# A change to a kernel

A Trainium2 kernel in raw Bass. Each change is traced through the code before it is run; then its result is given, and at the end why.

## The inputs

From the reference program:

~~~python
kernel_name = 'mk_adaln_d2_jaxref_r8_4f40ed'
~~~

The reference program's inputs, by name, type and shape:

~~~text
L0_attn_x: float32 [16, 512, 128]
L0_attn_w_attn: float32 [128, 384]
L0_attn_w_proj: float32 [128, 128]
L0_ffn_W_r: float32 [128, 128]
L0_ffn_W_k: float32 [128, 128]
L0_ffn_W_v: float32 [128, 128]
L0_ffn_mu_r: float32 [128]
L0_ffn_mu_k: float32 [128]
L0_c: float32 [16, 128]
L0_wmod: float32 [128, 768]
L1_attn_Wq: float32 [128, 128]
L1_attn_Wk: float32 [128, 128]
L1_attn_Wv: float32 [128, 128]
L1_attn_Wg: float32 [128, 128]
L1_attn_Wo: float32 [128, 128]
L1_attn_gn_w: float32 [128]
L1_attn_gn_b: float32 [128]
L1_ffn_Wqkv: float32 [384, 128]
L1_ffn_bqkv: float32 [384]
L1_ffn_Wo: float32 [128, 128]
L1_ffn_bo: float32 [128]
L1_ffn_g1: float32 [128]
L1_ffn_be1: float32 [128]
L1_ffn_g2: float32 [128]
L1_ffn_be2: float32 [128]
L1_ffn_Wg: float32 [8, 128]
L1_ffn_W1: float32 [8, 128, 512]
L1_ffn_b1: float32 [8, 512]
L1_ffn_W2: float32 [8, 512, 128]
L1_ffn_b2: float32 [8, 128]
L1_c: float32 [16, 128]
L1_wmod: float32 [128, 768]
~~~

## The kernel

This version passes the check below. Parts that the changes do not touch are left out, as marked.

~~~python
from contextlib import ExitStack
import concourse.bass as bass
from concourse import mybir
F32 = mybir.dt.float32
I32 = mybir.dt.int32
U32 = mybir.dt.uint32
ALU = mybir.AluOpType
ACT = mybir.ActivationFunctionType
AX = mybir.AxisListType
B, T, C = 16, 512, 128
P = 128
TPB = T // P
NT = B * TPB
H, D = 16, 8
EPS = 1e-5
EPS_DEN = 1e-6
GATE_MIN = 0.25
FH, FD = 4, 32
E, DF = 8, 512
FC = DF // P
SLOTS = 71
CAP = B * T + P
TO, RS, MR, XO, GO = P, P + 1, P + 2, P + 3, 2 * P + 3
ROW = 3 * P + 3
NEG = -2.0 ** 100
PE_ = P + E
# ... lines 27 to 30 left out
def wait(e, sem, value):
    if isinstance(value, int) and value <= 0:
        return
    e.wait_ge(sem, value)
def prologue(nc, A, K):
    with ExitStack() as ctx:
        sb = lambda n, s, d=F32: ctx.enter_context(nc.sbuf_tensor(n, s, d))
        sem = lambda n: ctx.enter_context(nc.semaphore(n))
        ps = [ctx.enter_context(nc.psum_tensor(f"p0_{i}", [P, 512], F32)) for i in range(8)]
# ... lines 40 to 64 left out
        def diagonals(e, g, done):
            if g >= 2:
                e.wait_ge(wg_ps, g - 1)
            e.tensor_tensor(diag[:, g % 2, :, :], K.ident[:, :].unsqueeze(1).to_broadcast([P, 4, P]),
                            gates[:, g // 4, 4 * (g % 4):4 * (g % 4) + 4].unsqueeze(2).to_broadcast([P, 4, P]),
                            ALU.mult).then_inc(done, 1)
        with nc.Block() as block:
            @block.sync
            def _(sp):
                sp.dma_start(craw[0:16, :], A["L0_c"]).then_inc(s_c, 16)
                sp.dma_start(craw[16:32, :], A["L1_c"]).then_inc(s_c, 16)
                sp.dma_start(K.ident[:, :], A["k_ident"]).then_inc(ident_in, 16)
                for l in range(2):
                    sp.dma_start(wmod[l][:, :], A[f"L{l}_wmod"]).then_inc(s_mod, 16)
                for g in range(4):
                    sp.dma_start(K.X[:, 16 * g:16 * g + 16, :],
                                 A["L0_attn_x"].rearrange("b (t p) f -> p (b t) f", p=P)[:, 16 * g:16 * g + 16, :])\
                      .then_inc(K.x_in[g], 16)
                sp.wait_ge(s_v, 10 * 16)
                sp.wait_ge(s_tab, 3 * 16)
            @block.scalar
            def _(act):
                weights = [(raw[:, i, :], w) for i, w in enumerate(raws)]
                weights += [(raw8[:, :], A["L1_ffn_Wg"]), (K.wo1[:, :], A["L1_attn_Wo"]), (K.cmat[:, :], A["k_centre"])]
                for to, w in weights[0:8]:
                    act.dma_start(to, w).then_inc(s_w, 16)
                act.wait_ge(csT, 1)
                act.activation(sc[:, :], ps[0][:, 0:32], ACT.Silu).then_inc(silu_done, 1)
                for to, w in weights[8:]:
                    act.dma_start(to, w).then_inc(s_w, 16)
                act.dma_start(K.wqkv0[:, :], A["L0_attn_w_attn"]).then_inc(s_tab, 16)
                act.dma_start(K.utri[:, :], A["k_utri"]).then_inc(s_tab, 16)
                act.dma_start(K.blk[:, :, :], A["k_blk"].rearrange("p (h j) -> p h j", h=H)).then_inc(s_tab, 16)
                vecs = [A["L0_ffn_mu_r"], A["L0_ffn_mu_k"], A["L1_attn_gn_w"], A["L1_attn_gn_b"],
                        A["L1_ffn_bqkv"][0:P], A["L1_ffn_bqkv"][P:2 * P], A["L1_ffn_bqkv"][2 * P:3 * P], A["L1_ffn_g1"], A["L1_ffn_be1"]]
                for i, v in enumerate(vecs):
                    act.dma_start(K.cols[:, i:i + 1], col(v)).then_inc(s_v, 16)
                act.dma_start(bo_row[:, :], row(A["L1_ffn_bo"]).to_broadcast([P, P])).then_inc(s_v, 16)
                for g in range(3):
                    n = min(4, 11 - 4 * g)
                    act.wait_ge(wt_ps, g + 1)
                    act.activation(K.W[:, 4 * g:4 * g + n, :].rearrange("p a b -> p (a b)"), ps[2 + g][:, 0:n * P],
                                   ACT.Copy).then_inc(wt_done, 1)
                act.wait_ge(wt_ps, 4)
                act.activation(K.wg8[:, :], ps[5][:, 0:E], ACT.Copy).then_inc(wt_done, 1)
                for g in range(12):
                    act.wait_ge(wg_ps, g + 1)
                    act.activation(K.wgate[:, g // 4, 4 * (g % 4):4 * (g % 4) + 4, :].rearrange("p a b -> p (a b)"),
                                   ps[6 + g % 2][:, :], ACT.Copy).then_inc(wg_done, 1)
            @block.tensor
            def _(pe):
                pe.wait_ge(s_c, 32)
                pe.wait_ge(ident_in, 16)
                pe.transpose(ps[0][:, 0:32], craw[:, :], K.ident[0:32, 0:32]).then_inc(csT, 1)
                pe.wait_ge(silu_done, 1)
                pe.wait_ge(s_mod, 32)
                kinds = [(0, 0), (0, 1), (0, 3), (0, 4), (1, 0), (1, 1), (0, 2), (0, 5), (1, 2)]
                for i, (l, k) in enumerate(kinds):
                    mm = pe.matmul(ps[1][:, 16 * i:16 * i + 16], wmod[l][:, k * P:(k + 1) * P],
                                   sc[:, 16 * l:16 * l + 16], start=True, stop=True)
                mm.then_inc(mod_ps, 1)
                pe.wait_ge(crep, 1)
                pe.matmul(ps[0][:, 0:3 * P], sc_rep[:, :, :].rearrange("p a b -> p (a b)"),
                          wmod[1][:, 3 * P:6 * P], start=True, stop=True).then_inc(tab_ps, 1)
                pe.wait_ge(s_w, 15 * 16)
                for i in range(11):
                    o = ps[2 + i // 4][:, (i % 4) * P:(i % 4 + 1) * P]
                    if i == W_V1:
                        mm = pe.matmul(o, raw[:, i, :], K.cmat[:, :], start=True, stop=True)
                    else:
                        mm = pe.transpose(o, raw[:, i, :], K.ident[:, :])
                    if i % 4 == 3 or i == 10:
                        mm.then_inc(wt_ps, 1)
                pe.transpose(ps[5][:, 0:E], raw8[:, :], K.ident[0:E, 0:E]).then_inc(wt_ps, 1)
                pe.wait_ge(wt_done, 4)
                lhs = [K.W[:, W_PROJT, :], raw[:, 11, :], K.wo1[:, :]]
                for g in range(12):
                    if g == 0:
                        pe.wait_ge(diag_vec, 1)
                    else:
                        pe.wait_ge(diag_pool, g)
                    if g >= 2:
                        pe.wait_ge(wg_done, g - 1)
                    for j in range(4):
                        mm = pe.matmul(ps[6 + g % 2][:, j * P:(j + 1) * P], lhs[g // 4], diag[:, g % 2, j, :],
                                       start=True, stop=True)
                    mm.then_inc(wg_ps, 1)
                pe.wait_ge(vrep, 1)
                pe.matmul(ps[5][:, P:2 * P], bv_rep[:, :], K.W[:, W_FO, :], start=True, stop=True).then_inc(bo_ps, 1)
            @block.gpsimd
            def _(pool):
                pool.memset(K.eps[:, :], EPS).then_inc(zset, 1)
                pool.memset(K.kx[:, :, :, :], 0.0).then_inc(zset, 1)
                pool.memset(K.ax[:, :, :, :], 0.0).then_inc(zset, 1)
                pool.wait_ge(diag_vec, 1)
                for g in range(1, 12):
                    diagonals(pool, g, diag_pool)
            @block.vector
            def _(v):
                count = [0]
                def link(ins):
                    count[0] += 1
                    ins.then_inc(chain, 1)
                    v.wait_ge(chain, count[0])
                def clamp(out, x, tmp):
                    link(v.scalar_tensor_tensor(out=tmp[0], in0=x, scalar=-1.0, in1=x, op0=ALU.mult, op1=ALU.max))
                    link(v.tensor_scalar(tmp[1], x, 0.0, 2.0, ALU.is_ge, ALU.mult))
                    link(v.tensor_scalar(tmp[0], tmp[0], GATE_MIN, None, ALU.max))
                    link(v.scalar_tensor_tensor(out=out, in0=tmp[1], scalar=-1.0, in1=tmp[0],
                                                op0=ALU.add, op1=ALU.mult))
                def x_stats(n):
                    if n % 16 == 0:
                        v.wait_ge(K.x_in[n // 16], 16)
                    tile_stats(v, K, K.X, n, stats)
                v.wait_ge(silu_done, 1)
                v.tensor_copy(sc_rep[:, :, :], sc[:, 16:32].unsqueeze(1).to_broadcast([P, 8, 16])).then_inc(crep, 1)
                v.wait_ge(mod_ps, 1)
                link(v.tensor_copy(cg[2][:, :], ps[1][:, 96:144]))
                v.tensor_copy(K.mod[:, :, :].rearrange("p k b -> p (k b)"), ps[1][:, 0:96]).then_inc(mod_done, 1)
                clamp(gates[:, :, :].rearrange("p k b -> p (k b)"), cg[2][:, :], [cg[0][:, :], cg[1][:, :]])
                diagonals(v, 0, diag_vec)
                v.wait_ge(mod_done, 1)
                for k in (CA0, CB0, CA1):
                    link(v.tensor_scalar(K.mod[:, k, :], K.mod[:, k, :], 1.0, None, ALU.add))
                for n in range(32):
                    x_stats(n)
                v.wait_ge(s_v, 10 * 16)
                v.tensor_copy(bv_rep[:, :], K.cols[:, BV:BV + 1].to_broadcast([P, P])).then_inc(vrep, 1)
                for n in range(32, 48):
                    x_stats(n)
                v.wait_ge(tab_ps, 1)
                link(v.tensor_copy(K.tab[:, 0, :], ps[0][:, 0:P]))
                link(v.tensor_scalar(K.tab[:, 1, :], ps[0][:, P:2 * P], 1.0, None, ALU.add))
                link(v.tensor_copy(ct[2][:, :], ps[0][:, 2 * P:3 * P]))
                clamp(K.tab[:, 2, :], ct[2][:, :], [ct[0][:, :], ct[1][:, :]])
                for n in range(48, NT):
                    x_stats(n)
                v.wait_ge(bo_ps, 1)
                link(v.tensor_tensor(K.bo[:, :], ps[5][:, P:2 * P], bo_row[:, :], ALU.add))
def finish_stats_vector(v, K, var_ready, std_ready, rstd_ready, part=0, n=slice(0, NT)):
    mean0, m20, mean1, m21 = (K.bn[:, n, i] for i in (1, 2, 4, 5))
    v.tensor_tensor(K.diff[:, n], mean0, mean1, ALU.subtract).then_inc(var_ready, 1)
    v.tensor_tensor(K.var[:, n], m20, m21, ALU.add).then_inc(var_ready, 1)
    v.wait_ge(var_ready, 5 * part + 2)
    v.scalar_tensor_tensor(out=K.std[:, n], in0=K.diff[:, n], scalar=P / 4.0, in1=K.diff[:, n],
                           op0=ALU.mult, op1=ALU.mult).then_inc(var_ready, 1)
    v.wait_ge(var_ready, 5 * part + 3)
    v.tensor_tensor(K.var[:, n], K.var[:, n], K.std[:, n], ALU.add).then_inc(var_ready, 1)
    v.tensor_tensor(K.diff[:, n], mean0, mean1, ALU.add).then_inc(var_ready, 1)
    v.wait_ge(std_ready, part + 1)
    v.reciprocal(K.rstd[:, n], K.std[:, n]).then_inc(rstd_ready, 1)
    v.wait_ge(rstd_ready, 2 * part + 1)
    v.wait_ge(var_ready, 5 * part + 5)
    v.scalar_tensor_tensor(out=K.nmr[:, n], in0=K.diff[:, n], scalar=-0.5, in1=K.rstd[:, n],
                           op0=ALU.mult, op1=ALU.mult).then_inc(rstd_ready, 1)
def finish_stats_scalar(act, K, var_ready, std_ready, rstd_ready, part=0, n=slice(0, NT)):
    act.wait_ge(var_ready, 5 * part + 4)
    act.activation(K.std[:, n], K.var[:, n], ACT.Sqrt, bias=K.eps[:, 0:1], scale=1.0 / P).then_inc(std_ready, 1)
    act.wait_ge(rstd_ready, 2 * part + 2)
def tile_stats(v, K, x, n, done):
    v.bn_stats(K.bn[:, ds(n, 1), :].rearrange("p a f -> p (a f)"), x[:, ds(n, 1), :].rearrange("p a f -> p (a f)"))\
     .then_inc(done, 1)
def attention(nc, A, K, layer):
    J = 9 if layer == 0 else 8
    SC = D * J
    heads = [(0, 6), (6, 11), (11, 16)]
    sh, scl = (SA0, CA0) if layer == 0 else (SA1, CA1)
    with ExitStack() as ctx:
        sb = lambda n, s, d=F32: ctx.enter_context(nc.sbuf_tensor(f"a{layer}_{n}", s, d))
        sem = lambda n: ctx.enter_context(nc.semaphore(f"a{layer}_{n}"))
        pb = lambda n: ctx.enter_context(nc.psum_tensor(f"a{layer}_{n}", [P, 512], F32))
        pS = [pb(f"pS{c}") for c in range(3)]
        pR, pT, pQ, pI, pO = pb("pR"), pb("pT"), pb("pQ"), pb("pI"), pb("pO")
        xn = sb("xn", [P, TPB, P])
        hT = sb("hT", [P, TPB * P])
        qk = sb("qk", [P, TPB, 2 * P])
        vv = sb("vv", [P, TPB, H, J])
        kv = sb("kv", [P, 2, H, J, D])
        tt = sb("tt", [P, 2, H, J, D + 1])
        R = sb("R", [P, H, J])
        qT = sb("qT", [P, P])
        nd = sb("nd", [P, 2, H, J])
        rec = pO[:, 256:256 + H]
        y = sb("y", [P, P])
        yT = sb("yT", [P, P])
        if layer == 0:
            ea = sb("ea", [P, 2, 2 * P])
            eb = sb("eb", [P, 2, 2 * P])
            den = pO[:, 256 + H:256 + 2 * H]
            wqkv = K.wqkv0[:, :]
        else:
            ra = sb("ra", [P, 2, 2 * P])
            rb = sb("rb", [P, 2, 2 * P])
            gate = sb("gate", [P, 2 * T])
            sq = sb("sq", [P, P])
            vs = sb("vs", [P, H])
            sd = sb("sd", [P, H])
            yaff = sb("yaff", [P, P])
            wqkv = K.W[:, W_Q1:W_V1 + 1, :].rearrange("p a b -> p (a b)")
        var_ready, std_ready, rstd_ready = sem("var"), sem("std"), sem("rstd")
        half_done, tab_in = sem("half_done"), sem("tab_in")
        xn_ready, xn_T, hT_ready = sem("xn_ready"), sem("xn_T"), sem("hT_ready")
        qkv_ps, v_ready, e_ready, qk_ready = sem("qkv_ps"), sem("v_ready"), sem("e_ready"), sem("qk_ready")
        ones_set, relu_done = sem("ones_set"), sem("relu_done")
        gate_ps, gate_ready, rope_read, rope_b = sem("gate_ps"), sem("gate_ready"), sem("rope_read"), sem("rope_b")
        kv_ready, u_done, t_done, red_done = sem("kv_ready"), sem("u_done"), sem("t_done"), sem("red_done")
        p_done, r_ready, q_T, qT_ready = sem("p_done"), sem("r_ready"), sem("q_T"), sem("qT_ready")
        inter_ps, inter_ready = sem("inter_ps"), sem("inter_ready")
        den_done, rec_done, y_ready, y_T, yT_ready = (sem("den_done"), sem("rec_done"), sem("y_ready"),
                                                      sem("y_T"), sem("yT_ready"))
        aff_done, sq_done, var_done, sd_done = sem("aff_done"), sem("sq_done"), sem("var_done"), sem("sd_done")
        proj_ps, x_done, bn_done, x_out = sem("proj_ps"), sem("x_done"), sem("bn_done"), sem("x_out")
        gw_ready, x_back = sem("gw_ready"), sem("x_back")
        YT = P + H * J
        yT_read = yT_ready if layer == 0 else aff_done
        qk_free = qk_ready if layer == 0 else rope_read
        def tile(t, n):
            return t[:, ds(n, 1), :].rearrange("p a f -> p (a f)")
        def column(t, n):
            return t[:, ds(n, 1)]
        def near(b, t, d):
            if isinstance(b, int) and not 0 <= 4 * b + t + d < NT:
                return None
            return b + (t + d) // 4, (t + d) % 4
        def act_normalise(act, b, t):
            wait(act, xn_T, 4 * b - 3 + t)
            act.activation(xn[:, t, :], tile(K.X, 4 * b + t), ACT.Identity, bias=column(K.nmr, 4 * b + t),
                           scale=column(K.rstd, 4 * b + t)).then_inc(xn_ready, 1)
# ... lines 293 to 305 left out
        def bank_of(b, t, start):
            return (pQ, pO, pI, pR)[t] if start else pQ
# ... lines 308 to 355 left out
        def pool_rope(pool, b, t):
            m = 4 * b + t
            pool.wait_ge(rope_read, m + 1)
            pool.wait_ge(rope_b, 2 * m + 2)
            slot_free(pool, b, t)
            pool.tensor_tensor(qk[:, t, :], ra[:, t % 2, :], rb[:, t % 2, :], ALU.add).then_inc(qk_ready, 1)
# ... lines 362 to 506 left out
        def pe_gate(pe, b):
            pe.wait_ge(hT_ready, b + 1)
            pe.matmul(pT[:, :], K.W[:, W_G1, :], hT[:, :], start=True, stop=True).then_inc(gate_ps, 1)
# ... lines 510 to 588 left out
        with nc.Block() as block:
            @block.tensor
            def _(pe):
                pe_transpose_x(pe, 0)
                for t in range(TPB):
                    pe_qkv(pe, 0, t, start=True)
                if layer == 1:
                    pe_gate(pe, 0)
                pe_states(pe, 0, 0)
                pe_transpose_x(pe, 1)
                pe.wait_ge(v_ready, 4)
                pe.wait_ge(qk_free, 4)
                pe_batch(pe, 0, first=True)
                with pe.Fori(1, B - 2) as b:
                    pe_batch(pe, b)
                pe_batch(pe, B - 2)
                pe_batch(pe, B - 1, last=True)
                pe_project(pe, B - 1, 1)
                pe_transpose_y(pe, B - 1, 2)
                pe_project(pe, B - 1, 2)
                pe_transpose_y(pe, B - 1, 3)
                pe_project(pe, B - 1, 3)
            @block.scalar
            def _(act):
                finish_stats_scalar(act, K, var_ready, std_ready, rstd_ready)
                act.wait_ge(ones_set, 1)
                for t in range(TPB):
                    act_normalise(act, 0, t)
                act_modulate(act, 0)
                for t in range(TPB):
                    act_qkv(act, 0, t, start=True)
                for t in range(TPB):
                    act_normalise(act, 1, t)
                if layer == 1:
                    act_gate(act, 0, 0)
                act_batch(act, 0, 0)
                with act.Fori(0, B // 2 - 2) as i:
                    act_batch(act, 2 * i + 1, 1)
                    act_batch(act, 2 * i + 2, 0)
                act_batch(act, B - 3, 1)
                act_batch(act, B - 2, 0, more=False)
                act_batch(act, B - 1, 1, last=True, more=False)
                if layer == 1:
                    act_square(act, B - 1, 3)
                act_yT(act, B - 1, 2)
                if layer == 1:
                    act_sd(act, B - 1, 3)
                act_yT(act, B - 1, 3)
                if layer == 1:
                    finish_stats_scalar(act, K, var_ready, std_ready, rstd_ready, 1, slice(0, 8))
            @block.vector
            def _(v):
                v.memset(vv[:, :, :, :], 1.0).then_inc(ones_set, 1)
                finish_stats_vector(v, K, var_ready, std_ready, rstd_ready)
                for t in range(TPB):
                    vec_qk(v, 0, t, start=True)
                vec_batch(v, 0)
                with v.Fori(1, B - 1) as b:
                    vec_batch(v, b)
                vec_batch(v, B - 1, last=True)
                vec_sum(v, B - 1, 3)
                if layer == 1:
                    vec_var(v, NT - 1)
                vec_residual(v, B - 1, 1)
                if layer == 0:
                    vec_den(v, NT - 1, 3)
                vec_rec(v, NT - 1)
                vec_y(v, NT - 1, 3)
                for t in (2, 3):
                    vec_residual(v, B - 1, t)
                v.wait_ge(x_done, NT)
                if layer == 1:
                    v.wait_ge(x_back, 4 * 16)
                    for n in range(8):
                        tile_stats(v, K, K.X, n, bn_done)
                    v.wait_ge(bn_done, 8)
                    finish_stats_vector(v, K, var_ready, std_ready, rstd_ready, 1, slice(0, 8))
                if layer == 0:
                    for n in range(NT - 4, NT):
                        tile_stats(v, K, K.X, n, bn_done)
            @block.gpsimd
            def _(pool):
                if layer == 1:
                    pool.tensor_tensor(K.gw[:, :], K.rows[:, 2, :], K.tab[:, 2, :], ALU.mult).then_inc(gw_ready, 1)
                    for t in range(3):
                        pool_rope(pool, 0, t)
                pool_kv(pool, 0, 0)
                pool_batch(pool, 0, 0)
                with pool.Fori(0, B // 2 - 1) as i:
                    pool_batch(pool, 2 * i + 1, 1)
                    pool_batch(pool, 2 * i + 2, 0)
                pool_batch(pool, B - 1, 1, last=True)
                if layer == 1:
                    for t in (1, 2, 3):
                        pool_gate(pool, B - 1, t, 1)
            @block.sync
            def _(sp):
                if layer == 0:
                    row = lambda v: v.rearrange("(a n) -> a n", a=1)
                    sp.dma_start(K.rope_c[:, :, :], A["k_rope_c"].rearrange("(t p) n -> p t n", p=P)).then_inc(tab_in, 16)
                    sp.dma_start(K.rope_s[:, :, :], A["k_rope_s"].rearrange("(t p) n -> p t n", p=P)).then_inc(tab_in, 16)
                    sp.dma_start(K.mask[:, :], A["k_mask"]).then_inc(tab_in, 16)
                    for i, v in enumerate(("g1", "be1", "g2", "be2")):
                        sp.dma_start(K.rows[:, i, :], row(A["L1_ffn_" + v]).to_broadcast([P, P])).then_inc(tab_in, 16)
                    sp.dma_start(K.w1[:, :, 0:DF], A["L1_ffn_W1"].rearrange("e d f -> d e f")).then_inc(tab_in, 16)
                    sp.dma_start(K.w2[:, :, :, :], A["L1_ffn_W2"].rearrange("e (c p) f -> p e c f", p=P)).then_inc(tab_in, 16)
                    sp.dma_start(K.w1[:, :, DF + FC:], A["L1_ffn_b2"].rearrange("(a e) f -> a e f", a=1)
                                 .to_broadcast([P, E, P])).then_inc(tab_in, 16)
                    sp.wait_ge(tab_in, 10 * 16)
                if layer == 1:
                    by_batch = A["xs"].rearrange("(t p b) f -> b p t f", p=P, t=TPB)
                    by_group = A["xs"].rearrange("(g n p) f -> g p n f", p=P, n=4)
                    with sp.Fori(0, B - 1) as b:
                        sp.wait_ge(x_done, 4 * b + 4)
                        sp.dma_start(by_batch[ds(b, 1), :, :, :].rearrange("o p t f -> (o p) t f"),
                                     K.X[:, ds(4 * b, 4), :]).then_inc(x_out, 16)
                    for t in range(TPB):
                        sp.wait_ge(x_done, 4 * (B - 1) + t + 1)
                        sp.dma_start(by_batch[B - 1, :, t, :], K.X[:, 4 * (B - 1) + t, :]).then_inc(x_out, 16)
                        if t == 0:
                            sp.wait_ge(x_out, 16 * B)
                            for g in range(4):
                                sp.dma_start(K.X[:, 4 * g:4 * g + 4, :], by_group[g]).then_inc(x_back, 16)
                    sp.wait_ge(x_out, 16 * (B + 3))
                    sp.wait_ge(x_back, 4 * 16)
                    sp.wait_ge(gw_ready, 1)
def token_shift_ffn(nc, A, K):
    with ExitStack() as ctx:
        sb = lambda n, s, d=F32: ctx.enter_context(nc.sbuf_tensor(f"f_{n}", s, d))
        sem = lambda n: ctx.enter_context(nc.semaphore(f"f_{n}"))
        pb = lambda n: [ctx.enter_context(nc.psum_tensor(f"f_{n}{i}", [P, 512], F32)) for i in range(2)]
        pT, pK, pR, pV = pb("pT"), pb("pK"), pb("pR"), pb("pV")
        xn = sb("xn", [P, TPB, P])
        h = sb("h", [P, 2, T + 1])
        d, xr, xk, kr, ka, sg, vm = (sb(n, [P, 2, T]) for n in ("d", "xr", "xk", "kr", "ka", "sg", "vm"))
        var_ready, std_ready, rstd_ready = sem("var"), sem("std"), sem("rstd")
        xn_ready, xn_T, h_ready, col_zero = sem("xn_ready"), sem("xn_T"), sem("h_ready"), sem("col_zero")
        d_ready, xr_ready, xk_ready = sem("d_ready"), sem("xr_ready"), sem("xk_ready")
        k_ps, r_ps, v_ps = sem("k_ps"), sem("r_ps"), sem("v_ps")
        kr_ready, ka_ready, sg_ready, vm_ready = sem("kr_ready"), sem("ka_ready"), sem("sg_ready"), sem("vm_ready")
        x_done, bn_done, b2_done = sem("x_done"), sem("bn_done"), sem("b2_done")
        mean, be1, b1_raw, wg1 = sb("mean", [P, P]), sb("be1", [P, P]), sb("b1_raw", [E * FC, P]), sb("wg1", [P, E])
# ... lines 731 to 800 left out
        def vec_stats(v, b):
            for t in range(TPB):
                tile_stats(v, K, K.X, 4 * b + t, bn_done)
# ... lines 804 to 847 left out
        def pe_router(pe):
            pe.wait_ge(prep_done, 9)
            pe.matmul(router_o, wo_t[:, :], K.wv[:, P:], start=True, stop=True).then_inc(router_ps, 1)
# ... lines 851 to 855 left out
        def there(b):
            return not isinstance(b, int) or 0 <= b < B
        def pe_step(pe, s, p):
            if there(s - 1):
# ... lines 860 to 884 left out
        def pool_step(pool, s, p):
            if there(s + 1):
                pool_diff(pool, s + 1, 1 - p)
        def run(e, step, between=None):
            step(e, 0, 0)
            if between:
                between(e)
            step(e, 1, 1)
            with e.Fori(1, B // 2 - 2) as i:
                step(e, 2 * i, 0)
                step(e, 2 * i + 1, 1)
            for s in range(B - 4, B + 1):
                step(e, s, s % 2)
        with nc.Block() as block:
            @block.tensor
            def _(pe):
                pe_rows(pe)
                pe_h(pe, 0, 0)
                pe_columns(pe)
                pe_h(pe, 1, 1)
                run(pe, pe_step, between=pe_router)
            @block.scalar
            def _(act):
                finish_stats_scalar(act, K, var_ready, std_ready, rstd_ready)
                act_normalise(act, 0)
                act_h(act, 0, 0)
                act_normalise(act, 1)
                act_h(act, 1, 1)
                act_normalise(act, 2)
                run(act, act_step)
            @block.vector
            def _(v):
                v.memset(h[:, :, 0:1], 0.0).then_inc(col_zero, 1)
                finish_stats_vector(v, K, var_ready, std_ready, rstd_ready)
                vec_rows(v)
                vec_mix(v, 0, 0)
                vec_columns(v)
                run(v, vec_step, between=vec_router)
                v.wait_ge(x_done, B)
                vec_stats(v, B - 1)
            @block.gpsimd
            def _(pool):
                pool.tensor_copy(be1[:, :], K.cols[:, BE1:BE1 + 1].to_broadcast([P, P])).then_inc(prep_set, 1)
                pool.tensor_scalar(wg1[:, :], K.wg8[:, :], K.cols[:, G1:G1 + 1], None, ALU.mult).then_inc(prep_set, 1)
                b2 = K.w1[:, :, DF + FC:]
                pool.wait_ge(rstd_ready, 2)
                pool.tensor_tensor(b2, b2, K.rows[:, 1, :].unsqueeze(1).to_broadcast([P, E, P]), ALU.add).then_inc(b2_done, 1)
                pool.tensor_tensor(K.tab[:, 0, :], K.tab[:, 0, :], K.bo[:, :], ALU.add).then_inc(b2_done, 1)
                pool.wait_ge(col_zero, 1)
                pool_diff(pool, 0, 0)
                run(pool, pool_step)
            @block.sync
            def _(sp):
                sp.dma_start(mean[:, :], A["k_mean"]).then_inc(prep_in, 16)
                sp.dma_start(b1_raw[:, :], A["L1_ffn_b1"].rearrange("e (c p) -> (e c) p", p=P)).then_inc(prep_in, 16)
                sp.wait_ge(prep_in, 2 * 16)
def attend_and_route(nc, A, K, slot_row, expert):
    G = NT // 4
    UG, RG, VG = 7, 6, 5
    with ExitStack() as ctx:
        sb = lambda n, s, d=F32: ctx.enter_context(nc.sbuf_tensor(f"m_{n}", s, d))
        sem = lambda n: ctx.enter_context(nc.semaphore(f"m_{n}"))
        pb = lambda n: ctx.enter_context(nc.psum_tensor(f"m_{n}", [P, 512], F32))
        pT, pq, pk, pS, pO = (pb(n) for n in ("pT", "pq", "pk", "pS", "pO"))
        rows_ps = ctx.enter_context(nc.psum_tensor("m_rows_ps", [P, 3 * 512], F32))
        four = lambda at: rows_ps[:, at:at + 4 * PE_].rearrange("p (t f) -> p t f", f=PE_)
        pv, pU = four(512 - 3 * PE_), four(1024 - PE_)
        pos, sums = rows_ps[:, 0:8 * E].rearrange("p (e n) -> p e n", e=E), rows_ps[:, 8 * E:9 * E]
        rc, lg, first = pS[:, 0:16], pS[:, 64:64 + 8 * E].rearrange("p (n e) -> p n e", e=E), pS[:, 128:136]
        unit = lambda g: g // 2 if g < G - 2 else g - G // 2 + 1
        groups = lambda r: [2 * r, 2 * r + 1] if r < G // 2 - 1 else [r + G // 2 - 1]
        tiles = lambda r: 4 * len(groups(r))
        span = lambda r, n: slice(4 * (groups(r)[0] % n), 4 * (groups(r)[0] % n) + tiles(r))
        xn = sb("xn", [P, 4, P])
        U, S = sb("U", [P, 4 * UG, P]), sb("S", [P, 4 * RG, ROW])
        hT, qT = sb("hT", [P, 4 * P]), sb("qT", [P, 2, 4 * P])
        kc, kx = sb("kc", [P, 2, 4 * P]), K.kx
        v_ = sb("v", [P, VG, 4, PE_])
        sm, ex, pn = (sb(n, [P, 16, 32]) for n in ("sm", "ex", "pn"))
        mx, sm_sum = sb("mx", [P, 16]), sb("sum", [P, 16])
        mask = sb("mask", [2, P + 32], mybir.dt.bfloat16)
        pc, ax = sb("pc", [P, 2, 16, 32]), K.ax
        oT = sb("oT", [P, 4 * P])
        x_in = [sem(f"x_in{g}") for g in range(G)]
        stats, var_ready, std_ready, rstd_ready = sem("stats"), sem("var"), sem("std"), sem("rstd")
        xn_ready, h1_ready, h_ready = sem("xn_ready"), sem("h1_ready"), sem("h_ready")
        h_T, hT_ready, q_ps, k_ps, v_ps = sem("h_T"), sem("hT_ready"), sem("q_ps"), sem("k_ps"), sem("v_ps")
        q_ready, kc_ready, v_ready = sem("q_ready"), sem("kc_ready"), sem("v_ready")
        kx_in, ax_in = [sem(f"kx_in{i}") for i in range(2)], [sem(f"ax_in{i}") for i in range(2)]
        s_ps, mx_ready, sm_ready, ex_ready = sem("s_ps"), sem("mx_ready"), sem("sm_ready"), sem("ex_ready")
        sum_ready, rc_ready, pn_ready, pc_ready = sem("sum_ready"), sem("rc_ready"), sem("pn_ready"), sem("pc_ready")
        o_ps, oT_ready, w_ps, u_ready, bn_done = sem("o_ps"), sem("oT_ready"), sem("w_ps"), sem("u_ready"), sem("bn_done")
        gate_done, xb_ready, mask_ready, lg_ready = sem("gate_done"), sem("xb_ready"), sem("mask_ready"), sem("lg_ready")
        before, ones, steps = (sb(n, [P, P]) for n in ("before", "ones", "steps"))
        tie, caps, ids = sb("tie", [P, E]), sb("caps", [P, E]), sb("ids", [P, NT])
        c8, ubn = K.c8, sb("ubn", [P, 4, 6])
        uln, umv, pick, raw = sb("uln", [P, 8]), sb("umv", [P, 16, 2]), sb("pick", [P, 8, E]), sb("raw", [P, 16, E])
        gb = sb("gb", [P, P])
        best, posf = sb("best", [P, 8]), sb("posf", [P, 8])
        hot, upto, reset = (sb(n, [P, E, 9]) for n in ("hot", "upto", "reset"))
        dest = sb("dest", [P, 2, 8], U32)
        filled, count_, fill, ends, spare = (K.X[:, 7, E * i:E * i + E] for i in range(5))
        fill_i, fill_t, pad_at = (sb(n, [P, E], I32) for n in ("fill_i", "fill_t", "pad_at"))
        beyond = K.X[:, 0:5, :].rearrange("p a f -> p (a f)")[:, 0:SLOTS * E].rearrange("p (j e) -> p j e", e=E)
        pad = K.X[:, 8:12, :].rearrange("p a f -> p (a f)")[:, 0:ROW]
        expf, jump = K.X[:, 5, 0:SLOTS], K.X[:, 6, 0:SLOTS]
        scaled = sem("scaled")
        tab_in = sem("tab_in")
        ln_ready, uln_ready = sem("ln"), sem("uln")
        chain, hot_ready, pos_ps, pos_read, dest_ready = (sem("chain"), sem("hot_ready"), sem("pos_ps"), sem("pos_read"),
                                                          sem("dest_ready"))
        var_done, place_done, rstd_done, mr_done, sum_ps = (sem("var_done"), sem("place_done"), sem("rstd_done"),
                                                            sem("mr_done"), sem("sum_ps"))
        ones_set, pads_out, pads_ready = sem("ones_set"), sem("pads_out"), sem("pads_ready")
        gate_in = [sem(f"gate_in{i}") for i in range(RG)]
        xb_in, rows_out = [sem(f"xb_in{i}") for i in range(RG)], [sem(f"rows_out{i}") for i in range(RG)]
        flat = lambda t: t[:, :, :].rearrange("p a b -> p (a b)")
# ... lines 1002 to 1007 left out
        PARTS = {-4: (0, 2, 4), -3: (1, 4, 6), -1: (2, 6, 10), 3: (3, 10, 16)}
# ... lines 1009 to 1041 left out
        def pool_h(pool, g):
            pool.wait_ge(h1_ready, g + 1)
            pool.tensor_tensor(U[:, held(g), :], U[:, held(g), :], over(K.tab[:, 0, :]), ALU.add).then_inc(h_ready, 1)
# ... lines 1045 to 1109 left out
        def vec_max(v, g):
            v.wait_ge(s_ps, g + 1)
            v.tensor_reduce(mx[:, :], pS[:, :].rearrange("p (a s) -> p a s", s=32), AX.X, ALU.max).then_inc(mx_ready, 1)
# ... lines 1113 to 1245 left out
        def write_pad(q, e):
            at = q.value_load(pad_at[0:1, e:e + 1], min_val=0, max_val=E * CAP - P)
            q.dma_start(A["ys"][ds(at, P), :], pad).then_inc(pads_out, 16)
# ... lines 1249 to 1261 left out
        def act_scale_w1(act, e):
            act.activation(K.w1[:, e, 0:DF], K.w1[:, e, 0:DF], ACT.Identity, scale=K.cols[:, G1:G1 + 1]).then_inc(scaled, 1)
        def there(g):
            return 0 <= g < G
# ... lines 1266 to 1281 left out
        def act_step(act, s):
# ... lines 1283 to 1289 left out
            if there(s + 2):
                act_v(act, s + 2)
            if s == G - 1 or s == G:
                act_rstd(act, s - 9)
            if there(s - 1):
# ... lines 1295 to 1316 left out
        def vec_step(v, s, link):
# ... lines 1318 to 1339 left out
            if s in PARTS:
                vec_x_offset(v, *part_of(s))
            if s == G or s == G + 1:
                vec_dest(v, link, s - 10)
            if G - 1 <= s <= G + 1:
# ... lines 1345 to 1375 left out
        def even(g):
            return there(g) and g % 2 == 0
        def run(e, step, before={}):
            for s in range(-4, G + 5):
                if s in before:
                    before[s]()
                step(e, s)
        with nc.Block() as block:
            @block.sync
            def _(sp):
                xs = A["xs"].rearrange("(g n p) f -> g p n f", p=P, n=4)
                for g in range(4, G):
                    sp.dma_start(K.X[:, 4 * g:4 * g + 4, :], xs[g]).then_inc(x_in[g], 16)
                sp.dma_start(before[:, :], A["k_before"]).then_inc(tab_in, 16)
                sp.dma_start(caps[:, :], A["k_caps"]).then_inc(tab_in, 16)
                sp.dma_start(steps[:, :], A["k_steps"]).then_inc(tab_in, 16)
                sp.dma_start(tie[:, :], A["k_tie"]).then_inc(tab_in, 16)
                sp.dma_start(ids[:, :], A["k_ids"]).then_inc(tab_in, 16)
                def sp_xb(sp, g):
                    sp.wait_ge(xb_ready, g + 1)
                    if g >= RG:
                        sp.wait_ge(rows_out[g % RG], 64 * (g // RG))
                    sp.dma_start(S[:, ring(g), XO:GO], K.X[:, 4 * g:4 * g + 4, :]).then_inc(xb_in[g % RG], 16)
                def sp_step(sp, s):
                    if there(s + 2):
                        sp_kx(sp, s + 2)
                    if there(s - 2):
                        sp_xb(sp, s - 2)
                    if there(s):
                        sp_ax(sp, s)
                run(sp, sp_step)
                sp.wait_ge(pads_ready, 3)
                for e in range(0, E, 2):
                    write_pad(sp, e)
                sp.wait_ge(pads_out, 16 * (E + SLOTS - NT))
                sp.wait_ge(tab_in, 5 * 16)
            @block.tensor
            def _(pe):
                run(pe, pe_step)
                pe.wait_ge(pos_read, 9)
                pe.matmul(sums, ones[:, :], upto[:, :, 8], start=True, stop=True).then_inc(sum_ps, 1)
            @block.scalar
            def _(act):
                act.preload_act_table_set("natural_log_exp_and_others")
                run(act, act_step)
                act.wait_ge(pads_ready, 3)
                for e in range(1, E, 2):
                    write_pad(act, e)
            @block.vector
            def _(v):
                count = [0]
                def link(ins):
                    count[0] += 1
                    ins.then_inc(chain, 1)
                    v.wait_ge(chain, count[0])
                v.tensor_tensor(gb[:, :], K.rows[:, 3, :], K.tab[:, 2, :], ALU.mult).then_inc(gate_done, 1)
                def set_tables():
                    v.wait_ge(tab_in, 5 * 16)
                    link(v.memset(reset[:, :, :], 1.0))
                    link(v.memset(reset[:, :, 0:1], 0.0))
                    link(v.tensor_copy(hot[:, :, 0], caps[:, :]))
                def after_step(k):
                    for g in range(3):
                        v.wait_ge(xb_in[g], 16)
                    v.memset(pad, 0.0).then_inc(pads_ready, 1)
                    v.wait_ge(pads_ready, 1)
                    v.memset(pad[:, TO:TO + 1], float(B * T)).then_inc(pads_ready, 1)
                run(v, lambda v, s: vec_step(v, s, link),
                    before={0: set_tables, 12: lambda: after_step(12)})
                v.wait_ge(sum_ps, 1)
                link(v.tensor_copy(filled, sums))
                v.tensor_copy(pad_at[:, :], filled).then_inc(pads_ready, 1)
                link(v.scalar_tensor_tensor(out=count_, in0=caps[:, :], scalar=-float(P), in1=filled,
                                            op0=ALU.mult, op1=ALU.add))
                link(v.tensor_scalar(fill_i[:, :], count_, float(P - 1), None, ALU.add))
                link(v.tensor_scalar(fill_t[:, :], fill_i[:, :], 7, 7, ALU.logical_shift_right, ALU.logical_shift_left))
                link(v.tensor_copy(fill, fill_t[:, :]))
                link(v.tensor_tensor_scan(ends, ones[:, 0:E], fill, 0.0, ALU.mult, ALU.add))
                link(v.tensor_scalar(spare, fill, -1.0, float(CAP), ALU.mult, ALU.add))
                link(v.tensor_tensor(beyond, ends.unsqueeze(1).to_broadcast([P, SLOTS, E]),
                                     steps[:, 0:SLOTS].unsqueeze(2).to_broadcast([P, SLOTS, E]), ALU.is_le))
                link(v.tensor_reduce(expf, beyond, AX.X, ALU.add))
                link(v.tensor_scalar(expf, expf, float(E - 1), None, ALU.min))
                link(v.tensor_copy(expert[:, :], expf))
                link(v.tensor_tensor(beyond, beyond, spare.unsqueeze(1).to_broadcast([P, SLOTS, E]),
                                     ALU.mult))
                link(v.tensor_reduce(jump, beyond, AX.X, ALU.add))
                link(v.tensor_tensor(slot_row[:, :], jump, steps[:, 0:SLOTS], ALU.add))
            @block.gpsimd
            def _(pool):
                pool.tensor_copy(mask[:, :], K.mask[:, :]).then_inc(mask_ready, 1)
                pool.memset(ones[:, :], 1.0).then_inc(ones_set, 1)
                run(pool, pool_step)
                for i in range(RG):
                    pool.wait_ge(rows_out[i], 64 * ((G - 1 - i) // RG + 1))
def run_experts(nc, A, K, slot_row, expert, out):
    ROWS = 20
    with ExitStack() as ctx:
        sb = lambda n, s, d=F32: ctx.enter_context(nc.sbuf_tensor(f"x_{n}", s, d))
        sem = lambda n: ctx.enter_context(nc.semaphore(f"x_{n}"))
        pb = lambda n: ctx.enter_context(nc.psum_tensor(f"x_{n}", [P, 512], F32))
        pT, pA, pB, pZ = ([pb(f"{n}{i}") for i in range(2)] for n in ("pT", "pA", "pB", "pZ"))
        yl, yn, o = sb("yl", [P, ROWS, ROW]), sb("yn", [P, 6, P]), sb("o", [P, 4, P])
        place = sb("place", [P, SLOTS], U32)
        yT, w1, hT = sb("yT", [P, 2, P]), sb("w1", [P, 4, DF + FC + P]), sb("hT", [P, 2, DF])
        yb, u, tm = sb("yb", [P, 4, P]), sb("u", [P, 8, P]), sb("tm", [P, 2, P])
        bn, mv = sb("bn", [P, 4, 6]), sb("mv", [P, 2, 4, 2])
        sd, rs = sb("sd", [P, 4]), sb("rs", [P, 2, 4])
        yg_ready, yn_ready, place_ready = sem("yg_ready"), sem("yn_ready"), sem("place_ready")
        y_in, z_out = [sem(f"y_in{s}") for s in range(ROWS)], [sem(f"z_out{s}") for s in range(4)]
        y_T, yT_ready, w1_ready, h_ps, h_act, h_vec, z_ps = (
            sem(n) for n in ("y_T", "yT_ready", "w1_ready", "h_ps", "h_act", "h_vec", "z_ps"))
        yb_ready, u_ready, bn_ready, mv_ready, sd_ready, rs_ready, tm_ready, o_ready = (
            sem(n) for n in ("yb_ready", "u_ready", "bn_ready", "mv_ready", "sd_ready", "rs_ready", "tm_ready", "o_ready"))
        half = FC // 2 * P
        token_rows = out.rearrange("b t f -> (b t) f")
        def load_expert(e, j):
            return e.value_load(expert[0:1, j:j + 1], min_val=0, max_val=E - 1)
        def y_arrived(e, j):
            e.wait_ge(y_in[j % ROWS], 16 * (j // ROWS + 1))
        def sp_rows(sp, j):
            at = sp.value_load(slot_row[0:1, j:j + 1], min_val=0, max_val=E * CAP + P * (SLOTS - NT - 1))
            wait(sp, yn_ready, j - ROWS + 1)
            wait(sp, o_ready, j - ROWS + 1)
            if j >= ROWS:
                sp.wait_ge(place_ready, (j - ROWS) // 4 + 1)
            sp.dma_start(yl[:, j % ROWS, :], A["ys"][ds(at, P), :]).then_inc(y_in[j % ROWS], 16)
        def act_yn(act, j):
            y_arrived(act, j)
            wait(act, y_T, j - 5)
            wait(act, yg_ready, j - 5)
            r = j % ROWS
            act.activation(yn[:, j % 6, :], yl[:, r, 0:P], ACT.Identity, bias=yl[:, r, MR:MR + 1],
                           scale=yl[:, r, RS:RS + 1]).then_inc(yn_ready, 1)
        def pe_T(pe, j):
            pe.wait_ge(yn_ready, j + 1)
            wait(pe, yT_ready, j - 1)
            pe.transpose(pT[j % 2][:, 0:P], yn[:, j % 6, :], K.ident[:, :]).then_inc(y_T, 1)
        def act_yT(act, j):
            act.wait_ge(y_T, j + 1)
            wait(act, h_ps, j - 1)
            act.activation(yT[:, j % 2, :], pT[j % 2][:, 0:P], ACT.Copy).then_inc(yT_ready, 1)
        def act_w1(act, j):
            e = load_expert(act, j)
            wait(act, h_act, j - 3)
            wait(act, h_vec, j - 3)
            wait(act, yb_ready, j - 3)
            act.activation(w1[:, j % 4, :], K.w1[:, ds(e, 1), :].rearrange("p a f -> p (a f)"), ACT.Copy)\
               .then_inc(w1_ready, 1)
        def vec_yg(v, j):
            v.wait_ge(yn_ready, j + 1)
            wait(v, u_ready, j - 3)
            v.tensor_tensor(yb[:, j % 4, :], yn[:, j % 6, :], K.rows[:, 0, :], ALU.mult).then_inc(yg_ready, 1)
# ... lines 1529 to 1606 left out
        def pool_scatter(pool, j):
            pool.wait_ge(o_ready, j + 1)
            pool.wait_ge(place_ready, j // 4 + 1)
            pool.indirect_dma_start(out=token_rows, out_offset=bass.IndirectOffsetOnAxis(ap=place[:, j:j + 1], axis=0),
                                    in_=o[:, j % 4, :], in_offset=None, bounds_check=B * T - 1, oob_is_err=False)\
                .then_inc(z_out[j % 4], 16)
        with nc.Block() as block:
            @block.gpsimd
            def _(pool):
                pool_places(pool, 0)
                for j in range(SLOTS):
                    if j % 4 == 0 and j + 4 < SLOTS:
                        pool_places(pool, j // 4 + 1)
                    pool_scatter(pool, j)
                for s in range(4):
                    pool.wait_ge(z_out[s], 16 * ((SLOTS + 3 - s) // 4))
            @block.sync
            def _(sp):
                for j in range(SLOTS):
                    sp_rows(sp, j)
            @block.tensor
            def _(pe):
                pe_T(pe, 0)
                pe_T(pe, 1)
                pe_h(pe, 0)
                for j in range(SLOTS):
                    e = load_expert(pe, j)
                    if j + 2 < SLOTS:
                        pe_T(pe, j + 2)
                    if j + 1 < SLOTS:
                        pe_h(pe, j + 1)
                    pe_z(pe, j, e)
            @block.scalar
            def _(act):
                for j in range(3):
                    act_w1(act, j)
                for j in range(4):
                    act_yn(act, j)
                act_yT(act, 0)
                act_yT(act, 1)
                act_h(act, 0)
                for j in range(SLOTS):
                    if j + 2 < SLOTS:
                        act_yT(act, j + 2)
                    if j + 4 < SLOTS:
                        act_yn(act, j + 4)
                    if j + 1 < SLOTS:
                        act_h(act, j + 1)
                    if j + 3 < SLOTS:
                        act_w1(act, j + 3)
                    if j >= 4 and j % 4 == 0:
                        act_sd(act, j // 4 - 1)
                act_sd(act, (SLOTS - 1) // 4)
            @block.vector
            def _(v):
                vec_yg(v, 0)
                vec_yb(v, 0)
                vec_h(v, 0)
                for j in range(SLOTS):
                    if j + 1 < SLOTS:
                        vec_yg(v, j + 1)
                        vec_h(v, j + 1)
                        vec_yb(v, j + 1)
                    if j >= 4 and j % 4 == 0:
                        vec_mv(v, j // 4 - 1)
                    vec_u(v, j)
                    if j >= 4:
                        if j % 4 == 0:
                            vec_rs(v, j // 4 - 1)
                        vec_tm(v, j - 4)
                    vec_bn(v, j)
                    if j >= 4:
                        vec_o(v, j - 4)
                vec_mv(v, (SLOTS - 1) // 4)
                vec_rs(v, (SLOTS - 1) // 4)
                for j in range(SLOTS - 4, SLOTS):
                    vec_tm(v, j)
                    vec_o(v, j)
def constants():
    import numpy as np
    k = {}
    i = np.arange(P)
# ... lines 1689 to 1691 left out
    k["k_caps"] = np.tile((CAP // P * np.arange(E, dtype=np.float32))[None, :], (P, 1))
    k["k_pad"] = np.zeros((P, ROW), np.float32)
    k["k_pad"][:, TO] = B * T
    k["k_mean"] = (np.eye(P) - 1.0 / P).astype(np.float32)
    k["k_steps"] = np.tile(P * np.arange(P, dtype=np.float32)[None, :], (P, 1))
    k["k_centre"] = (np.eye(P) - (i[:, None] // D == i[None, :] // D) / D).astype(np.float32)
    k["k_blk"] = np.repeat((i[:, None] // D == np.arange(H)[None, :]).astype(np.float32), 9, axis=1)
    inv = (np.float32(1.0) / np.float32(10000.0) ** (np.arange(0, D, 2, dtype=np.float32) / np.float32(D))).astype(np.float32)
    freqs = (np.arange(T, dtype=np.float32)[:, None] * inv[None, :]).astype(np.float32)
    emb = np.concatenate([freqs, freqs], axis=-1)
    cos, sin = np.cos(emb).astype(np.float64), np.sin(emb).astype(np.float64)
    sin[:, :D // 2] *= -1.0
    gam = 1.0 - 2.0 ** (-5.0 - np.arange(H))
    t = np.arange(T)[:, None, None]
    up = gam[None, :, None] ** t * D ** -0.5
    down = gam[None, :, None] ** (-t)
    for name, f in (("k_rope_c", cos), ("k_rope_s", sin)):
        q = (f[:, None, :] * up).reshape(T, P)
        kk = (f[:, None, :] * down).reshape(T, P)
        k[name] = np.concatenate([q, kk], axis=1).astype(np.float32)
    side, own = np.arange(2)[:, None], (i[None, :] % 32) // 16
    k["k_mask"] = np.concatenate([side == own, np.where(side == own[:, 0:32], 0.0, NEG)], axis=1).astype(np.float32)
    k["k_tie"] = np.tile((E - np.arange(E, dtype=np.float32))[None, :], (P, 1))
    k["k_ids"] = (T * (i[:, None] % B) + i[:, None] // B + P // B * np.arange(NT)[None, :]).astype(np.float32)
    return k
_INS = ['L0_attn_x', 'L0_attn_w_attn', 'L0_attn_w_proj', 'L0_ffn_W_r', 'L0_ffn_W_k', 'L0_ffn_W_v', 'L0_ffn_mu_r',
        'L0_ffn_mu_k', 'L0_c', 'L0_wmod', 'L1_attn_Wq', 'L1_attn_Wk', 'L1_attn_Wv', 'L1_attn_Wg', 'L1_attn_Wo',
        'L1_attn_gn_w', 'L1_attn_gn_b', 'L1_ffn_Wqkv', 'L1_ffn_bqkv', 'L1_ffn_Wo', 'L1_ffn_bo', 'L1_ffn_g1',
        'L1_ffn_be1', 'L1_ffn_g2', 'L1_ffn_be2', 'L1_ffn_Wg', 'L1_ffn_W1', 'L1_ffn_b1', 'L1_ffn_W2', 'L1_ffn_b2',
        'L1_c', 'L1_wmod']
class Kept:
    pass
def build(nc, A, out):
    K = Kept()
    with ExitStack() as ctx:
        sb = lambda n, s, d=F32: ctx.enter_context(nc.sbuf_tensor(n, s, d))
        sem = lambda n: ctx.enter_context(nc.semaphore(n))
        K.X = sb("X", [P, NT, P])
        K.bn, K.diff, K.var, K.std = sb("bn", [P, NT, 6]), sb("diff", [P, NT]), sb("var", [P, NT]), sb("std", [P, NT])
        K.rstd, K.nmr, K.eps = sb("rstd", [P, NT]), sb("nmr", [P, NT]), sb("eps", [P, 1])
        K.ident, K.utri = sb("ident", [P, P]), sb("utri", [P, P])
        K.W = sb("W", [P, 11, P])
        K.wg8, K.cols, K.mod, K.tab = sb("wg8", [P, E]), sb("cols", [P, 10]), sb("mod", [P, 6, B]), sb("tab", [P, 3, P])
        K.gw = sb("gw", [P, P])
        K.bo, K.rows, K.mask = sb("bo", [P, P]), sb("rows", [P, 4, P]), sb("mask", [2, P + 32])
        K.kx, K.ax = sb("kx", [P, 2, FH, 4 * P]), sb("ax", [P, 2, 4, 4 * P])
        K.wv, K.wo, K.c8 = sb("wv", [P, PE_]), sb("wo", [P, PE_]), sb("c8", [P, E])
        K.w1, K.w2 = sb("w1", [P, E, DF + FC + P]), sb("w2", [P, E, FC, P])
        K.x_in = [sem(f"x_in{g}") for g in range(4)]
        with ExitStack() as early:
            sb2 = lambda n, s, d=F32: early.enter_context(nc.sbuf_tensor(n, s, d))
            K.wgate = sb2("wgate", [P, 3, B, P])
            K.wqkv0, K.wo1, K.cmat = sb2("wqkv0", [P, 3 * P]), sb2("wo1", [P, P]), sb2("cmat", [P, P])
            K.blk = sb2("blk", [P, H, 9])
            K.rope_c, K.rope_s = sb2("rope_c", [P, TPB, 2 * P]), sb2("rope_s", [P, TPB, 2 * P])
            prologue(nc, A, K)
            attention(nc, A, K, 0)
            token_shift_ffn(nc, A, K)
            attention(nc, A, K, 1)
        clear_semaphores(nc)
        slot_row, expert = sb("slot_row", [P, SLOTS], I32), sb("expert", [P, SLOTS], I32)
        attend_and_route(nc, A, K, slot_row, expert)
        run_experts(nc, A, K, slot_row, expert, out)
def clear_semaphores(nc):
    released = sorted(nc.released_uncleared_semaphores)
    with nc.Block() as block:
        @block.gpsimd
        def _(pool):
            start = 0
            for i in range(1, len(released) + 1):
                if i == len(released) or released[i] != released[i - 1] + 1:
                    pool.sem_clear(range(released[start], released[i - 1] + 1))
                    start = i
def kernel(**inputs):
    import numpy as np
    import concourse.bacc as _bacc
    from concourse.bass_utils import run_bass_kernel_spmd as _run
    nc = _bacc.Bacc("TRN2", target_bir_lowering=False, num_devices=1)
    arrays, A = {}, {}
    for name in _INS:
        a = np.ascontiguousarray(inputs[name])
        arrays[f"in_{name}_dram"] = a
        A[name] = nc.dram_tensor(f"in_{name}_dram", a.shape, mybir.dt.from_np(a.dtype), kind="ExternalInput").ap()
    for name, a in constants().items():
        arrays[f"in_{name}_dram"] = a
        A[name] = nc.dram_tensor(f"in_{name}_dram", a.shape, mybir.dt.from_np(a.dtype), kind="ExternalInput").ap()
    A["xs"] = nc.dram_tensor("xs", (B * T, C), F32, kind="Internal").ap()
    A["ys"] = nc.dram_tensor("ys", (E * CAP + (SLOTS - NT) * P, ROW), F32, kind="Internal").ap()
    out = nc.dram_tensor("out_0_dram", (B, T, C), F32, kind="ExternalOutput").ap()
    build(nc, A, out)
    r = _run(nc, [arrays], core_ids=[0])
    return r.results[0]["out_0_dram"]
~~~

## The check

Each version is built for the chip and then run in the instruction-level simulator with its race detector on. The run must end, and the outputs must be finite and agree with the reference within bounds. A version can fail by a data race, a semaphore race, a deadlock, NaN or inf, wrong values, a read of memory that it has not written, or a refusal by the build. The simulator fills memory that was never written with NaN and refuses most reads of bytes that still belong to an earlier tile.

## Change 1, to the kernel above

~~~diff
--- before.py
+++ after.py
@@ -669,6 +669,7 @@
             @block.gpsimd
             def _(pool):
                 if layer == 1:
+                    clear_semaphores(pool, sorted(nc.released_uncleared_semaphores))
                     pool.tensor_tensor(K.gw[:, :], K.rows[:, 2, :], K.tab[:, 2, :], ALU.mult).then_inc(gw_ready, 1)
                     for t in range(3):
                         pool_rope(pool, 0, t)
@@ -1466,6 +1467,7 @@
                 pool.tensor_copy(mask[:, :], K.mask[:, :]).then_inc(mask_ready, 1)
                 pool.memset(ones[:, :], 1.0).then_inc(ones_set, 1)
                 run(pool, pool_step)
+                clear_semaphores(pool, sorted(nc.released_uncleared_semaphores))
                 for i in range(RG):
                     pool.wait_ge(rows_out[i], 64 * ((G - 1 - i) // RG + 1))
 def run_experts(nc, A, K, slot_row, expert, out):
@@ -1748,20 +1750,15 @@
             attention(nc, A, K, 0)
             token_shift_ffn(nc, A, K)
             attention(nc, A, K, 1)
-        clear_semaphores(nc)
         slot_row, expert = sb("slot_row", [P, SLOTS], I32), sb("expert", [P, SLOTS], I32)
         attend_and_route(nc, A, K, slot_row, expert)
         run_experts(nc, A, K, slot_row, expert, out)
-def clear_semaphores(nc):
-    released = sorted(nc.released_uncleared_semaphores)
-    with nc.Block() as block:
-        @block.gpsimd
-        def _(pool):
-            start = 0
-            for i in range(1, len(released) + 1):
-                if i == len(released) or released[i] != released[i - 1] + 1:
-                    pool.sem_clear(range(released[start], released[i - 1] + 1))
-                    start = i
+def clear_semaphores(pool, released):
+    start = 0
+    for i in range(1, len(released) + 1):
+        if i == len(released) or released[i] != released[i - 1] + 1:
+            pool.sem_clear(range(released[start], released[i - 1] + 1))
+            start = i
 def kernel(**inputs):
     import numpy as np
     import concourse.bacc as _bacc
~~~

### Trace

1. The diff, hunk by hunk.
 - Hunk 1, `attention`: when `layer == 1`, the first instructions of the gpsimd stream become `clear_semaphores(pool, sorted(nc.released_uncleared_semaphores))`, ahead of the `K.gw` product. It touches only semaphores released by then.
 - Hunk 2, `attend_and_route`: the same call sits after `run(pool, pool_step)` and before the six `rows_out` waits.
 - Hunk 3, `build` and the helper: the call between `attention(nc, A, K, 1)` and the `slot_row` allocation goes, and with it one whole `nc.Block()`. The helper now takes an engine and a list.
 - No tile, bank, shape or data index changes.

2. Names. `nc` is the first parameter of both `attention` and `attend_and_route`, so the closures reach `nc.released_uncleared_semaphores`. `clear_semaphores` is a module function defined before `kernel` runs, and neither function binds that name locally. The new signature `(pool, released)` matches both calls, and the old one-argument call is gone. The operand of `pool.sem_clear` is still a range issued from gpsimd, as in the old block. This closes.

3. The grouping loop. For a list such as [10, 11, 12, 20, 21]: `start` is 0; i=3 sees 20 != 13 and clears range(10, 13), and `start` becomes 3; i=5 is the end and clears range(20, 22). An empty list gives range(1, 1), no trip. A range never spans a missing number, so a live semaphore lying between two released ones is not cleared.

4. Which semaphores does hunk 1 clear? While layer 1 is traced, the stacks of `prologue`, `attention` layer 0 and `token_shift_ffn` have been closed. The 43 semaphores of layer 1 are held by its own open `ctx`, and the four `K.x_in` are held by the outer `ctx` of `build`. None of these is released. The set is the three earlier phases.

5. Could an increment or wait on one of those still be outstanding? That needs the end of a Block to order all engines. Code outside the change shows that it does: in the prologue only sync waits `sp.wait_ge(s_tab, 3 * 16)`, yet layer 0 uses `K.wqkv0` on the tensor engine with no wait for that load, and layer 1's gpsimd reads `K.tab` with no printed semaphore against the writers of an earlier phase. The phase boundary is therefore a real join, and it lies before hunk 1's clear.
 DMA increments can outlive the issuing engine, so I look for a wait on each. Prologue: `s_c` to 32, `ident_in` to 16, `s_mod` to 32 and `s_w` to 15*16 on the tensor engine (8 + 7 loads, as 12 raws imply with three more), `s_v` 10*16 and `s_tab` 3*16 on sync. Layer 0: ten loads on `tab_in` (2 + 1 + 4 + 3), waited with 10*16. FFN: `prep_in` two loads, waited with 2*16. The full counts mean that all sixteen increments per DMA have arrived, as the Trainium skill's DMA page states. No late increment can land on a cleared semaphore in the printed code.

6. Engine increments without a wait: `zset` in the prologue has three increments from gpsimd and no printed wait, and layer 0's final `bn_done` increments also lack one. Is their end ordered with the clear? They belong to engines that have joined at the phase end, and layer 0's `bn` data is itself read by the next phase's `finish_stats_vector` on that join; `K.kx` and `K.eps` likewise. For FFN the last vector work, `vec_stats(v, B - 1)`, is of the same kind, followed by a join that layer 1 needs for its data. This closes on the same join, now only one phase earlier than before.

7. Hunk 2's set. While `attend_and_route` is traced, the earlier three phases are already cleared, so the list holds layer 1's 43. Its own semaphores (`x_in`, `rows_out` and the rest) are open in `ctx`. The six waits that follow the clear, for example `pool.wait_ge(rows_out[0], 64 * 3)` from (15 - 0) // 6 + 1 = 3, use held semaphores, so the clear does not erase their counts.
 Are layer 1's DMAs finished? `x_out`: 15 loop stores plus 4 give 19, and `16 * (B + 3)` is 304 = 19 * 16. `x_back`: four loads, waited at 4*16 by vector and by sync. Both are complete before that phase's end.

8. Who reuses the numbers, and is each clear before the first reuse? The numbers cleared in hunk 1 can be given out to `attend_and_route` or later, not to layer 1, because layer 1 opens its semaphores before the Block. Layer 1's end join lies between. The numbers cleared in hunk 2 can go only to `run_experts`, after the end join of `attend_and_route`. In neither phase does a `sem(...)` call follow the clear inside the printed Block. No increment can precede its clear.

9. Does the supply of semaphores hold, now that fewer are clean at each point? Assume that an uncleared number is not given out.
 Old peak at layer 1, printed names only: 4 `K.x_in` + 23 prologue + 43 + 24 FFN (20 plus `prep_in`, `prep_set`, `prep_done`, `router_ps`) + 43 = 137. That built.
 New at `attend_and_route`: 4 + 43 uncleared + 87 (16 `x_in`, 18 of `gate_in`/`xb_in`/`rows_out`, 53 others) = 134.
 New at `run_experts`: 4 + 87 uncleared + 42 (3 + 20 + 4 + 7 + 8) = 133.
 Both are below 137, and below the 256 that the Trainium skill's overview gives. Unprinted declarations could shift these by a few.

10. The removed Block also removed one join between layer 1 and `attend_and_route`. Does anything need two? `early` closes after layer 1, so `wgate`, `rope_c` and the like may be overlaid by the new phase's tiles; their readers finished at layer 1's own end. The reload of `K.X` groups 0 to 3 is closed by `x_back`. The stores to `xs` are closed by the 304 count before sync in the next phase loads `xs[g]`. The act/vector statistics pair ends on `act.wait_ge(rstd_ready, 2 * part + 2)`. One join suffices, as it does between the other phases.

11. Can the added instructions block? A clear waits on nothing printed; in hunk 1 the next gpsimd work is the `K.gw` product, with its data ready since the phase start. In hunk 2 the clear follows `pool_step` work and precedes waits whose increments come from DMAs already issued. No cycle appears. `pe_batch`, `act_batch`, `act_step` and others are partly left out, but they use held semaphores only.

12. Weighing. No fault was found. The riskiest access is hunk 1's clear while other engines run layer 1; it closes on the disjointness of released and held numbers and on the join proved by the unwaited `K.wqkv0` use. What remains is how the allocator treats a number cleared inside a running Block, and the few unprinted semaphores in step 9. The forecast is that the version passes.

Verdict before the run: it passes the check (chance of passing: 88 in 100).

### Result

The version failed with a semaphore race.

~~~text
SemaphoreRace: Pool (I-8991) clears semaphore 140:m_pads_ready from 3 to 0 but is not ordered after these increments of it, which may then land after it:
  DVE (I-8499) (incremented it to 3)
~~~

## Trying a fix

The message says that Pool clears semaphore 140, `m_pads_ready`, while DVE's increment to 3 is unordered with it. That increment is on `v.tensor_copy(pad_at[:, :], filled)`, the third on `pads_ready`; `pool` never waits for it. The only printed clear inside that phase is the one change 1 put after `run(pool, pool_step)`. Its list must then hold a number that `attend_and_route` itself holds. Likely `nc.released_uncleared_semaphores` keeps numbers that hunk 1 cleared and that were handed out again; the old kernel read it only once. Cleared there, `rows_out` could also lose its counts. The repair has to give hunk 2 only the numbers that layer 1 releases. A difference of the set around `attention(nc, A, K, 1)` yields these whether or not a clear removes its numbers.

~~~diff
--- before.py
+++ after.py
@@ -1468,5 +1468,5 @@
                 pool.memset(ones[:, :], 1.0).then_inc(ones_set, 1)
                 run(pool, pool_step)
-                clear_semaphores(pool, sorted(nc.released_uncleared_semaphores))
+                clear_semaphores(pool, K.spent)
                 for i in range(RG):
                     pool.wait_ge(rows_out[i], 64 * ((G - 1 - i) // RG + 1))
@@ -1750,5 +1750,7 @@
             attention(nc, A, K, 0)
             token_shift_ffn(nc, A, K)
+            earlier = set(nc.released_uncleared_semaphores)
             attention(nc, A, K, 1)
+            K.spent = sorted(set(nc.released_uncleared_semaphores) - earlier)
         slot_row, expert = sb("slot_row", [P, SLOTS], I32), sb("expert", [P, SLOTS], I32)
         attend_and_route(nc, A, K, slot_row, expert)
~~~

`K.spent` is taken before `attend_and_route` opens a semaphore, so it holds layer 1's numbers alone, and their increments end before that phase. `m_pads_ready` should no longer be cleared, and the six `rows_out` waits keep their counts. The clear stays inside the running Block. The risk is how the allocator books numbers: it may have given `attend_and_route` one of layer 1's, or may leave `run_experts` short. Chance of passing: 60 in 100.

The patched version passed the check.

The pass confirms that the second call's list was the fault: taken before `attend_and_route` opens a semaphore, and less the earlier numbers, the same clear passes. The run does not separate the earlier reading from the subtraction, so why 140 was listed stays likely. It is a cure that keeps both clears inside their phases and adds no wait. It was not run on a chip. The first call still reads the list after layer 1 has opened its semaphores; it could be fixed beforehand too.

## Why change 1 failed

The deciding rule comes from the message: a clear must be ordered after the increments that it wipes. A number that is live in the running phase therefore may not be in the list unless the increments that the clear can wipe, and the waits that need their count, are ordered before the clear. The original kernel was protected because it built its list, and cleared, in a separate Block between phases, before `attend_and_route` took its semaphores.

A chip could be harmed (not run): the Trainium skill's overview says that engines synchronize only through semaphores. A clear that lands before `act.wait_ge(pads_ready, 3)` or the sync wait passes could leave that wait short for ever.

The trace in hindsight. Step 7 went wrong: "the earlier three phases are already cleared, so the list holds layer 1's 43. Its own semaphores ... are open in `ctx`." It assumed, from the attribute's name, that a number once cleared and handed out again is not listed. The passing kernel gave no support: it read the list once, before `attend_and_route` opened its semaphores. Step 7's claim about the six `rows_out` waits rests on the same assumption, so it was not established either.

Step 8 held the likely missing link, that numbers cleared in layer 1 can go to `attend_and_route`, but concluded "No increment can precede its clear". Its claim that the numbers cleared in hunk 2 "can go only to `run_experts`" was false: number 140 was in use by `attend_and_route` when it was cleared. Holding the second list against those numbers, and then looking for a wait between Vector's `pads_ready` increments and Pool's clear, would have shown the risk. Step 11 likewise assumed that the clears touched nothing live. Step 12 named the first clear as the riskiest; the failure was at the second. The counts of 43, 87 and 42 in step 9 recount correctly, but supply was not the issue: the patched version opens the same semaphores and passes.

To carry over. When a bulk semaphore clear moves into a running phase, check when its list is taken and whether numbers cleared earlier and reissued can still be in it; for any live one, look for what orders the clear after every increment that it can wipe and after every wait that needs the count.
